# A change to a kernel

A Trainium2 kernel in raw Bass. Each change is traced through the code before it is run; then its result is given, and at the end why.

## The inputs

The reference program's inputs, by name, type and shape:

~~~text
x: float32 [8, 128, 128]
ctx_768: float32 [8, 128, 96]
mask_BxS_bf1: bool [8, 128]
mask_BxS2_bf1: bool [8, 128]
mask_BxS2_bk0: bool [8, 128]
L0_attn_Wq: float32 [128, 1024]
L0_attn_Wk: float32 [128, 1024]
L0_attn_Wv: float32 [128, 1024]
L0_attn_Wo: float32 [1024, 128]
L0_xattn_Wq: float32 [128, 512]
L0_xattn_Wk: float32 [96, 512]
L0_xattn_Wv: float32 [96, 512]
L0_xattn_Wout: float32 [512, 128]
L0_xattn_bout: float32 [128]
L0_ffn_router_w: float32 [8, 128]
L0_ffn_w1: float32 [8, 128, 512]
L0_ffn_b1: float32 [8, 512]
L0_ffn_w2: float32 [8, 512, 128]
L0_ffn_b2: float32 [8, 128]
L1_attn_Wq: float32 [16, 128, 64]
L1_attn_Wk: float32 [16, 128, 64]
L1_attn_Wv: float32 [16, 128, 64]
L1_attn_proj_w: float32 [128, 1024]
L1_attn_proj_b: float32 [128]
L1_xattn_Wq: float32 [128, 128]
L1_xattn_Wk: float32 [96, 128]
L1_xattn_Wv: float32 [96, 128]
L1_xattn_W_film_in: float32 [128, 256]
L1_xattn_b_film_in: float32 [256]
L1_xattn_W_film_out: float32 [128, 256]
L1_xattn_b_film_out: float32 [256]
L1_xattn_g_norm_in: float32 [128]
L1_xattn_b_norm_in: float32 [128]
L1_xattn_g_norm_out: float32 [128]
L1_xattn_b_norm_out: float32 [128]
L1_xattn_g_ffn: float32 [128]
L1_xattn_b_ffn: float32 [128]
L1_xattn_W1: float32 [128, 512]
L1_xattn_b1: float32 [512]
L1_xattn_W2: float32 [512, 128]
L1_xattn_b2: float32 [128]
L1_xattn_log_dt: float32 [128]
L1_xattn_A_re: float32 [128, 64]
L1_xattn_A_im: float32 [128, 64]
L1_xattn_C_re: float32 [128, 64]
L1_xattn_C_im: float32 [128, 64]
L1_xattn_D_skip: float32 [128]
L1_xattn_mod_gate: float32 []
L1_ffn_wqkv: float32 [2, 128, 1536]
L1_ffn_q_scale: float32 [2, 64]
L1_ffn_k_scale: float32 [2, 64]
L1_ffn_wo: float32 [2, 512, 128]
L1_ffn_ln_g: float32 [2, 128]
L1_ffn_ln_b: float32 [2, 128]
L1_ffn_w1: float32 [2, 128, 682]
L1_ffn_b1: float32 [2, 682]
L1_ffn_w2: float32 [2, 341, 128]
L1_ffn_b2: float32 [2, 128]
L2_attn_Wq: float32 [128, 128]
L2_attn_bq: float32 [128]
L2_attn_Wk: float32 [128, 128]
L2_attn_bk: float32 [128]
L2_attn_Wv: float32 [128, 128]
L2_attn_bv: float32 [128]
L2_attn_Wo: float32 [128, 128]
L2_attn_bo: float32 [128]
L2_attn_rel_k_emb: float32 [257, 8]
L2_attn_rel_v_emb: float32 [257, 8]
L2_xattn_Wq: float32 [128, 128]
L2_xattn_Wk: float32 [96, 128]
L2_xattn_Wv: float32 [96, 128]
L2_xattn_Wo: float32 [128, 128]
L2_ffn_gate_w: float32 [128, 8]
L2_ffn_w1: float32 [8, 128, 512]
L2_ffn_w2: float32 [8, 512, 128]
L3_attn_Wq_down: float32 [128, 1024]
L3_attn_Wk_down: float32 [128, 1024]
L3_attn_Wv_down: float32 [128, 1024]
L3_attn_Wq_up_c: float32 [64, 4]
L3_attn_Wq_up_e: float32 [64, 4]
L3_attn_Wk_up_c: float32 [64, 4]
L3_attn_Wk_up_e: float32 [64, 4]
L3_attn_Wv_up: float32 [64, 8]
L3_attn_Wc: float32 [128, 128]
L3_xattn_ln_x_g: float32 [96]
L3_xattn_ln_x_b: float32 [96]
L3_xattn_ln_l_g: float32 [128]
L3_xattn_ln_l_b: float32 [128]
L3_xattn_qn_g: float32 [64]
L3_xattn_kn_g: float32 [64]
L3_xattn_Wq: float32 [128, 128]
L3_xattn_Wkv: float32 [256, 96]
L3_xattn_Wlkv: float32 [256, 128]
L3_xattn_Wo: float32 [128, 128]
L3_xattn_bo: float32 [128]
L3_ffn_w_g: float32 [128, 8]
L3_ffn_c_fc: float32 [8, 128, 512]
L3_ffn_c_proj: float32 [8, 512, 128]
~~~

## The kernel

This version passes the check below. Parts that the changes do not touch are left out, as marked.

~~~python
import itertools
from contextlib import ExitStack
import numpy as np
import concourse.bass as bass
from concourse import mybir
LAYERS = (0, 1, 2, 3, 4, 5, 6, 7, 8, 9, 10, 11)
ALU = mybir.AluOpType
ACT = mybir.ActivationFunctionType
F32 = mybir.dt.float32
BF16 = mybir.dt.bfloat16
AX_X = mybir.AxisListType.X
ds = bass.ds
# ... lines 13 to 47 left out
class Core:
# ... lines 49 to 74 left out
    def keep_clock(self, bank, n):
        out = self.ps[bank][:, :].rearrange("p (n k) -> p n k", k=P)
        for _ in range(n):
            self.nc.tensor.matmul(out, self.ident[:, :], self.ident[:, :].unsqueeze(1).broadcast_to([P, 4, P]),
                                  start=True, stop=True)
# ... lines 80 to 116 left out
    (ones_set, x_out, biased, filled, emptied, scores, tops, shifted, turned, exped, valued, inverse, normed, added) = (
        core.count(n) for n in (
            "ones_set", "x_out", "x_biased", "bank_filled", "bank_emptied", "attn_scores", "attn_tops", "attn_shifted",
            "attn_turned", "attn_exped", "attn_valued", "attn_inverse", "attn_normed", "attn_added"))
# ... lines 121 to 303 left out
    def __init__(self, core, src=None, out=None, earlier=None):
        self.core, self.nc = core, core.nc
# ... lines 306 to 317 left out
        nc, core, half = self.nc, self.core, B // 2
# ... lines 319 to 328 left out
        core, half = self.core, B // 2
# ... lines 330 to 340 left out
        core, half = self.core, B // 2
# ... lines 342 to 351 left out
class SmallHeads:
# ... lines 353 to 355 left out
    def __init__(self, core, c, wo, more=None, o=None):
        self.core, self.nc, self.wo = core, core.nc, wo
# ... lines 358 to 426 left out
    def pe(self, pe, bias, before_scores, first_wait):
        for p in range(-2, self.STEPS + 3):
            if p == 0:
                self.core.keep_clock(*first_wait)
# ... lines 431 to 511 left out
    ones_set, keys_made, values_made, keys_out, keys_read, keys_out1, values_out, x_out, queries_made, queries_out = (
        core.count(n) for n in ("ones_set", "keys_made", "values_made", "keys_out", "keys_read",
                                                "keys_out1", "values_out", "x_out", "queries_made", "queries_out"))
# ... lines 515 to 595 left out
    (ones_set, eff_made, eff_out, x_out, made, rotated, k_summed, q_summed, keys_out, values_made, values_out) = (
        core.count(n) for n in ("ones_set", "eff_made", "eff_out", "x_out", "made", "rotated",
                                                "k_summed", "q_summed", "keys_out", "values_made", "values_out"))
# ... lines 599 to 705 left out
        self.core, self.nc, self.tag = core, core.nc, tag
# ... lines 707 to 709 left out
        self.picks, self.before = [c.take(B, 8) for _ in range(2)], [c.take(B, 8) for _ in range(2)]
# ... lines 711 to 834 left out
def mixture(core, tag, c, w1, w2, act_func, route, aside=None):
# ... lines 836 to 843 left out
    x_out, up_made, up_out, down_made, added = (core.count(n) for n in (
        "x_out", "expert_up", "expert_act", "expert_down", "expert_added"))
    loads = [core.count(f"expert_weights{s}") for s in range(2)]
    with nc.Block(tag, no_gpsimd_drain=True) as block:
# ... lines 848 to 864 left out
        def _(pe):
# ... lines 866 to 884 left out
            core.keep_clock(UP_BANKS[0], 3)
# ... lines 886 to 897 left out
            core.keep_clock(UP_BANKS[0], 1)
# ... lines 899 to 966 left out
def layer_l3_ffn(core, tag, w, w1, w2):
# ... lines 968 to 985 left out
    x_out, up_made, up_out, down_made, added, filled, emptied = (core.count(n) for n in (
        "x_out", "expert_up", "expert_act", "expert_down", "expert_added", "bank_filled", "bank_emptied"))
# ... lines 988 to 993 left out
    with nc.Block(tag, no_gpsimd_drain=True) as block:
# ... lines 995 to 1041 left out
        def _(pe):
# ... lines 1043 to 1073 left out
            core.keep_clock(UP_BANKS[0], 2)
# ... lines 1075 to 1178 left out
def layer_l0_ffn(core, tag, w, w1, w2):
# ... lines 1180 to 1199 left out
        core.count(n) for n in (
            "route_chain", "route_logits", "route_shifted", "route_exp", "route_by_token", "route_by_expert",
            "route_chosen", "route_gates", "route_picks", "route_counts", "x_out", "rows_loaded", "attn_tops",
            "attn_shifted", "attn_scores", "qk_out", "attn_projected", "attn_exped", "attn_valued", "attn_outs",
            "bank_filled", "bank_emptied", "attn_turned", "attn_added"))
# ... lines 1205 to 1208 left out
    with nc.Block(tag, no_gpsimd_drain=True) as block:
# ... lines 1210 to 1224 left out
        def _(pe):
            core.keep_clock(0, 3)
# ... lines 1227 to 1231 left out
            core.keep_clock(2, 1)
            pe.wait_ge(ready.sem, ready.at(0))
            nc.tensor.transpose(ps[1][0:64, 0:P], flat(prob), core.ident[:, :]).then_inc(turned.sem, turned.up())
            core.keep_clock(2, 2)
# ... lines 1236 to 1376 left out
    both = c.take(2 * CH, D)
# ... lines 1378 to 1385 left out
        core.count(n) for n in (
            "x_out", "keys_out1", "keys_out", "keys_made", "attn_tops", "attn_exped", "attn_turned", "qk_out",
            "exped_left", "queries_made", "queries_out", "attn_shifted", "attn_scores", "attn_inverse", "attn_normed",
            "attn_valued", "attn_outs", "attn_projected", "attn_added"))
# ... lines 1390 to 1534 left out
def layer_l1_attn(core, tag, w):
# ... lines 1536 to 1554 left out
        core.count(n) for n in (
            "ones_set", "x_out", "bank_filled", "bank_emptied", "v_stored", "v_loaded0", "v_loaded1",
            "attn_scores", "attn_tops", "attn_shifted", "attn_turned", "attn_exped", "attn_valued", "attn_inverse",
            "attn_normed", "attn_added"))
# ... lines 1559 to 1571 left out
    with nc.Block(tag, no_gpsimd_drain=True) as block:
# ... lines 1573 to 1598 left out
        def _(pe):
# ... lines 1600 to 1620 left out
            core.keep_clock(O_BANKS[0], 2)
# ... lines 1622 to 1765 left out
        super().__init__(core, out=out, earlier=earlier)
# ... lines 1767 to 1784 left out
        super().__init__(core, out=out)
        self.first, self.chained = core.count("norm_first"), core.count("chained")
    def pool(self, pool, h):
        core, tt, rows = self.core, self.nc.gpsimd.tensor_tensor, slice(B // 2 * h, B // 2 * (h + 1))
# ... lines 1789 to 1798 left out
def layer_l3_xattn(core, tag, w):
# ... lines 1800 to 1804 left out
    wo, bo = w.take(D), w.take(D)
    gx, bx, gl, bl, gq, gk = (w.take(1) for _ in range(6))
    lat, latT, cnT = c.take(B, D), c.take(B * P), c.take(B * P)
    sq, normed_keys, qk = c.take(2, BANK), c.take(B, P), c.take(4, P)
    qT, kT = c.take(B, P), c.take(B, 2 * P)
    vaug = c.take(B * 4, K + 1).rearrange("p (b n h) d -> p b n h d", b=B, n=2)
    shift, prob = c.take(2, BANK), c.take(8, P).rearrange("p (h n) t -> p h n t", h=2)
    ss, rn, power = c.take(2 * B), c.take(2 * B), c.take(2 * B)
    ss2, rn2 = c.take(8), c.take(8)
    top, inv, o, oT = c.take(2, 2), c.take(4), c.take(2, P), c.take(2, P)
    norm = NormTwice(core, lat)
    half = lambda h: slice(h * BANK, h * BANK + BANK)
    in_half = lambda h: slice(B // 2 * h, B // 2 * (h + 1))
    in_step = lambda s: slice(2 * s, 2 * s + 2)
    rows = lambda h: slice(K * h, K * h + K)
    flat = lambda ap: ap.rearrange("p a b -> p (a b)")
    by_head = lambda ap: ap.rearrange("p (n k) -> p n k", k=K)
    by_key = lambda ap: ap.rearrange("p (b k) -> p b k", b=2)
    (ones_set, context_turned, context_out, keys_made, values_made, values_out, squared, reduced, clamped, rooted,
     keys_normed, keys_turned, keys_out, x_out, biased, made, made_squared, made_reduced, made_clamped, made_rooted,
     made_normed, made_turned, queries_out, lat_values, lat_values_out, scores, tops, shifted, turned, exped, valued,
     inverse, divided, turned_out, outT, projected, added) = (
        core.count(n) for n in (
            "ones_set", "qk_turned", "keys_out1", "keys_made", "values_made", "values_out", "squared", "reduced",
            "summed", "rooted", "united", "turned_half", "keys_out", "x_out", "x_biased", "qk_made", "made_squared",
            "made_reduced", "made_clamped", "made_rooted", "added_half", "keys_read", "queries_out", "queries_made",
            "qk_out", "attn_scores", "attn_tops", "attn_shifted", "attn_turned", "attn_exped", "attn_valued",
            "attn_inverse", "attn_normed", "attn_turned_out", "attn_outT", "attn_projected", "attn_added"))
    TURNS = range(-2, STEPS + 1)
    with nc.Block(tag, no_gpsimd_drain=True) as block:
        @block.gpsimd
        def _(pool):
            nc.gpsimd.memset(vaug[:, :, :, :, K:K + 1], 1.0).then_inc(ones_set.sem, ones_set.up())
            nc.gpsimd.memset(power, -0.5).then_inc(ones_set.sem, ones_set.up())
            for h in range(2):
                norm.pool(pool, h)
            pool.wait_ge(ones_set.sem, ones_set.at(1))
            pool.wait_ge(clamped.sem, clamped.at(0))
            nc.gpsimd.tensor_tensor(rn, ss, power, ALU.pow).then_inc(rooted.sem, rooted.up())
            pool.wait_ge(*core.w_loaded[tag])
            for s in range(STEPS):
                pool.wait_ge(made_clamped.sem, made_clamped.at(s))
                nc.gpsimd.tensor_tensor(rn2, ss2, power[:, 0:8], ALU.pow).then_inc(made_rooted.sem, made_rooted.up())
                if s < 2:
                    pool.wait_ge(norm.xn.sem, norm.batch(norm.xn, B - 1))
                    xs = core.x[:, in_half(s), :]
                    nc.gpsimd.tensor_tensor(xs, xs, bo.unsqueeze(1).broadcast_to([P, B // 2, D]), ALU.add) \
                        .then_inc(biased.sem, biased.up())
        @block.tensor
        def _(pe):
            for n in range(2):
                for b in range(B // 2 * n, B // 2 * (n + 1)):
                    t = nc.tensor.transpose(ps[n][0:CTX, b % 4 * P:(b % 4 + 1) * P], core.ctxk[:, b, :], core.ident[:, :])
                t.then_inc(context_turned.sem, context_turned.up())
            pe.wait_ge(*core.w_loaded[tag])
            for n in range(2):
                pe.wait_ge(context_out.sem, context_out.at(n))
                for first, weight, count in ((2, wkc, keys_made), (4, wvc, values_made)):
                    for b in range(B // 2 * n, B // 2 * (n + 1)):
                        t = nc.tensor.matmul(ps[first + n][:, b % 4 * P:(b % 4 + 1) * P], cnT[0:CTX, b * P:(b + 1) * P],
                                             weight[0:CTX, :], start=True, stop=True)
                    t.then_inc(count.sem, count.up())
            for h in range(2):
                norm.pe(pe, h, 6 + h)
            def make(s):
                if s == 0:
                    pe.wait_ge(values_out.sem, values_out.at(1))
                if s % 2 == 0:
                    pe.wait_ge(x_out.sem, x_out.at(s // 2))
                if s > 0:
                    pe.wait_ge(made_normed.sem, made_normed.at(s - 1))
                for b in range(2 * s, 2 * s + 2):
                    t = nc.tensor.matmul(ps[4][:, b % 2 * 2 * P:(b % 2 + 1) * 2 * P], latT[:, b * P:(b + 1) * P], wqk,
                                         start=True, stop=True)
                t.then_inc(made.sem, made.up())
            def make_values(s):
                if s > 0:
                    pe.wait_ge(queries_out.sem, queries_out.at(2 * (s - 1) + 1))
                for b in range(2 * s, 2 * s + 2):
                    t = nc.tensor.matmul(ps[5][:, b % 2 * P:(b % 2 + 1) * P], latT[:, b * P:(b + 1) * P], wvl,
# ... lines 1885 to 1891 stand in the diff
                    pe.wait_ge(keys_out.sem, keys_out.at(1))
                    if s > 0:
                        pe.wait_ge(shifted.sem, shifted.at(2 * (s - 1) + 1))
                    for h in range(H):
                        nc.tensor.matmul(ps[h][:, :], core.ones_bf[0:1, :],
                                         flat(core.lat_key_bias[0:1, 2 * s:2 * s + 2, :]), start=True, stop=False)
                    for b in range(2 * s, 2 * s + 2):
                        for h in range(H):
                            t = nc.tensor.matmul(ps[h][:, b % 2 * 2 * P:(b % 2 + 1) * 2 * P], qT[rows(h), b, :],
                                                 kT[rows(h), b, :], start=False, stop=(b % 2 == 1))
                            if b % 2 == 1:
                                t.then_inc(scores.sem, scores.up())
                if 0 <= s + 1 < STEPS:
                    pe.wait_ge(made_normed.sem, made_normed.at(s + 1))
                    pe.wait_ge(lat_values_out.sem, lat_values_out.at(s + 1))
                    for i in range(4):
                        t = nc.tensor.transpose(ps[5][:, i * P:(i + 1) * P], qk[:, i, :], core.ident[:, :])
                    t.then_inc(made_turned.sem, made_turned.up())
                if 0 <= s + 2 < STEPS:
                    make(s + 2)
                if s == -1:
                    pe.wait_ge(keys_normed.sem, keys_normed.at(1))
                    for n in range(2):
                        for b in range(B // 2 * n, B // 2 * (n + 1)):
                            t = nc.tensor.transpose(ps[n][:, b % 4 * P:(b % 4 + 1) * P], normed_keys[:, b, :], core.ident[:, :])
                        t.then_inc(keys_turned.sem, keys_turned.up())
                if 0 <= s - 1 < STEPS:
                    pe.wait_ge(divided.sem, divided.at(s - 1))
                    if s >= 2:
                        pe.wait_ge(added.sem, added.at(s - 2))
                    for i in range(2):
                        t = nc.tensor.transpose(ps[7][:, i * P:(i + 1) * P], o[:, i, :], core.ident[:, :])
                    t.then_inc(turned_out.sem, turned_out.up())
                if 0 <= s < STEPS:
                    for h in range(H):
                        pe.wait_ge(shifted.sem, shifted.at(2 * s + h))
                        if s > 0:
                            pe.wait_ge(exped.sem, exped.at(2 * (s - 1) + h))
                        else:
                            pe.wait_ge(keys_normed.sem, keys_normed.at(1))
                        for i in range(4):
                            t = nc.tensor.transpose(ps[2 + h][:, i * P:(i + 1) * P], shift[:, h, i * P:(i + 1) * P],
                                                    core.ident[:, :])
                        t.then_inc(turned.sem, turned.up())
                if 0 <= s + 2 < STEPS:
                    make_values(s + 2)
                if 0 <= s - 1 < STEPS:
                    pe.wait_ge(outT.sem, outT.at(s - 1))
                    for i in range(2):
                        t = nc.tensor.matmul(ps[7][:, (2 + i) * P:(3 + i) * P], oT[:, i, :], wo, start=True, stop=True)
                    t.then_inc(projected.sem, projected.up())
                if 0 <= s < STEPS:
                    if s > 0:
                        pe.wait_ge(divided.sem, divided.at(s - 1))
                    pe.wait_ge(lat_values_out.sem, lat_values_out.at(s))
                    for h in range(H):
                        pe.wait_ge(exped.sem, exped.at(2 * s + h))
                        for i in range(2):
                            for n in range(2):
                                t = nc.tensor.matmul(ps[6][:, (2 * i + h) * (K + 1):(2 * i + h + 1) * (K + 1)],
                                                     prob[:, h, 2 * i + n, :], vaug[:, 2 * s + i, n, h, :],
                                                     start=(n == 0), stop=(n == 1))
                    t.then_inc(valued.sem, valued.up())
        @block.scalar
        def _(act):
            core.load_table(ACT.Exp)
            act.wait_ge(*core.w_loaded[tag])
            for n in range(2):
                act.wait_ge(context_turned.sem, context_turned.at(n))
                nc.scalar.activation(cnT[0:CTX, half(n)], ps[n][0:CTX, :], ACT.Identity, bias=bx[0:CTX], scale=gx[0:CTX]) \
                    .then_inc(context_out.sem, context_out.up())
            for n in range(2):
                act.wait_ge(keys_made.sem, keys_made.at(n))
                nc.scalar.activation(sq[:, n, :], ps[2 + n][:, :], ACT.Square).then_inc(squared.sem, squared.up())
            act.wait_ge(ones_set.sem, ones_set.at(0))
            for n in range(2):
                act.wait_ge(values_made.sem, values_made.at(n))
                nc.scalar.copy(vaug[:, in_half(n), 0, :, 0:K],
                               ps[4 + n][:, :].rearrange("p (b h k) -> p b h k", b=4, h=2)) \
                    .then_inc(values_out.sem, values_out.up())
            for h in range(2):
# ... lines 1973 to 2070 left out
def layer_l2_attn(core, tag, w):
# ... lines 2072 to 2094 left out
        core.count(n) for n in ("attn_differed", "masked_out", "masked_dve", "keys_out1", "moved"))
# ... lines 2096 to 2098 left out
        core.count(n) for n in ("ones_set", "x_out", "queries_made", "keys_made", "values_made",
                                "queries_out", "keys_read", "keys_out", "values_out", "rel_made", "rel_out_act",
                                "rel_out_dve", "x_biased", "relv_made", "relv_act", "relv_dve", "relv_back",
                                "relv_inverse", "relv_normed", "relv_summed"))
    half = lambda h: slice(h * BANK, h * BANK + BANK)
    with nc.Block(tag, no_gpsimd_drain=True) as block:
# ... lines 2105 to 2125 left out
        def _(pe):
            pe.wait_ge(*core.w_loaded[tag])
            core.keep_clock(2, 3)
# ... lines 2129 to 2315 left out
def layer_l1_ffn(core, tag, w):
# ... lines 2317 to 2352 left out
        core.count(n) for n in (
            "ones_set", "x_biased", "x_turned", "keys_out1", "x_out", "qk_made", "squared", "values_made", "values_out",
            "reduced", "summed", "rooted", "united", "turned_half", "added_half", "qk_turned", "qk_out", "attn_scores",
            "attn_tops", "attn_shifted", "attn_turned", "attn_exped", "attn_valued", "attn_inverse", "attn_normed",
            "attn_turned_out", "attn_outT", "attn_projected", "attn_added", "made_turned", "keys_out", "shift_dve",
            "made_reduced", "made_clamped", "made_rooted", "made_normed", "gated_up", "gated_gelu", "gated_gate",
# ... lines 2359 to 2361 left out
    with nc.Block(tag, no_gpsimd_drain=True) as block:
# ... lines 2363 to 2418 left out
        def _(pe):
# ... lines 2420 to 2532 left out
            core.keep_clock(X_BANK[0][0], 2)
# ... lines 2534 to 2848 left out
    N, R, S = SSM, TAPS, SEGMENTS
# ... lines 2850 to 2932 left out
        core.count(n) for n in (
            "ones_set", "keys_made", "keys_out", "values_made", "values_out", "x_out", "queries_made", "queries_out",
            "chained", "inputs_ready", "attn_scores", "qk_out", "attn_tops", "removed", "negated", "attn_exped",
            "exped_left", "kept", "differed", "attn_inverse", "attn_turned", "mean_out",
            "attn_valued", "attn_outs", "attn_projected", "film_out", "inputs_modulated", "taps_stored", "rows_loaded",
            "outputs_modulated"))
# ... lines 2939 to 3170 left out
    (convolved, copied, turned, modulated, shifted, x_biased, x_out, up, gelu, down, added) = (
        core.count(n) for n in (
            "attn_scores", "qk_out", "attn_turned", "attn_tops", "attn_shifted", "x_biased", "x_out",
            "attn_projected", "attn_exped", "attn_valued", "attn_added"))
# ... lines 3175 to 3522 left out
~~~

## The check

Each version is built for the chip and then run in the instruction-level simulator with its race detector on. The run must end, and the outputs must be finite and agree with the reference within bounds. A version can fail by a data race, a semaphore race, a deadlock, NaN or inf, wrong values, a read of memory that it has not written, or a refusal by the build. The simulator fills memory that was never written with NaN and refuses most reads of bytes that still belong to an earlier tile.

## Change 1, to the kernel above

~~~diff
--- before.py
+++ after.py
@@ -1885,7 +1885,7 @@
                                          start=True, stop=True)
                 t.then_inc(lat_values.sem, lat_values.up())
             for s in TURNS:
-                if s == 0:
+                if s == -1:
                     core.keep_clock(7, 3)
                 if 0 <= s < STEPS:
                     pe.wait_ge(queries_out.sem, queries_out.at(2 * s + 1))
~~~

### Trace

1. The diff has one hunk, inside the tensor block of `layer_l3_xattn`. The guard of `core.keep_clock(7, 3)` changes from `s == 0` to `s == -1`. It touches PSUM bank 7 and reads `core.ident`. No semaphore, shape, tile or index changes, and the call still runs once.

2. What the call does: three times `nc.tensor.matmul(out, self.ident[:, :], ..., start=True, stop=True)`, where `out` is all of `ps[7]`. Each writes 4 x 128 = 512 fp32 columns on 128 partitions, the full 2 KiB bank. It has no wait and no `then_inc`. Operands and output are the same as before, so legality and memory space do not change.

3. Who else uses bank 7? Before the turns, `norm.pe(pe, h, 6 + h)` runs for h = 0 and 1, with banks 6 and 7. In the turns, the first use is at s = 1: `ps[7][:, i * P:(i + 1) * P]` takes the transposes of `o`, and `ps[7][:, (2 + i) * P:(3 + i) * P]` takes the projection. Both come after s = 0 as well as after s = -1, on the same queue.

4. Could the move harm the later transposes or projection? At s = 1 the transposes overwrite columns 0 to 255 and the projection starts with `start=True` on columns 256 to 511. TensorE matmuls complete in program order, as the Trainium skill's page "TensorE: Matmul & The Clock Gate" states. The filler values are gone before any reader. That side closes.

5. What about the earlier use, by the norm with h = 1? `norm.pe(pe, 1, 7)` leaves its result in bank 7, and another engine evacuates it into the second half of `latT`, counted by `x_out`. The body of that evacuation is left out. The printed lines `if s % 2 == 0: pe.wait_ge(x_out.sem, x_out.at(s // 2))` show two counts: `x_out.at(0)` for batches 0 to 3 and `x_out.at(1)` for 4 to 7, the halves `norm.pe` puts in banks 6 and 7.

6. Waits met by PE before the new place. Turn s = -2: the score branch is off; s + 1 = -1 is off; s + 2 = 0 calls `make(0)`. That waits `values_out.at(1)` and `x_out.at(0)`, skips `made_normed`, and issues two matmuls into bank 4. `make_values(0)` skips its `queries_out` wait and issues two matmuls into bank 5. Turn s = -1 then begins with the three writes to bank 7.

7. Does any of those waits imply `x_out.at(1)`? `values_out.at(1)` is raised by ScalarE copies of `ps[4 + n]`, printed before the `for h in range(2):` loop that follows. `x_out.at(0)` covers bank 6 only. Waits before the turns (`w_loaded`, `context_out`, those within `norm.pe`) precede or accompany the fill of bank 7 by PE itself, so none can witness a read of that fill. The evacuation of half 1 is unordered with the filler.

8. The old place, s = 0, for contrast. Turn s = -1 has passed `made_normed.at(0)`, `lat_values_out.at(0)`, `keys_normed.at(1)` and, in `make_values(1)`, `queries_out.at(1)`. If the engine that evacuates bank 7 does so ahead of its step work, those later counts carry the read of bank 7. The explicit `x_out.at(1)` comes only in `make(2)` of turn 0, after the old call too, so the old order rested on those transitive waits. All of them now stand behind the moved call.

9. Can time close the gap? After `x_out.at(0)` PE has only four short matmuls before the filler, while the other engine still has a whole-bank read of half 1 to do. The PSUM page of the Trainium skill says a TensorE write and an engine read on one bank and quadrant at once raise a collision, with no stalling by hardware. An overwrite before the read would also put identity values into `latT`.

10. Deadlock: the call waits on nothing and raises nothing, so every count keeps its order. Semaphore values are the same. Both close.

11. Weighing: the one fault is PE writing bank 7 at s = -1 against the `x_out` number 1 read of bank 7, with only `x_out.at(0)` awaited. A race detector should see it before wrong values are compared. The remaining doubt is the unprinted body of the norm. The forecast is a data race.

Verdict before the run: it fails with a data race (chance of passing: 7 in 100).

### Result

The version failed with a data race.

~~~text
PsumBankConflict: PSUM bank conflict (core 0): PE WRITE(bank7) and the earlier Activation READ(bank7) both use PSUM bank 7, partitions 0-31, and nothing orders them: the earlier instruction is Activation instruction #959 and engine PE is only synchronized with Activation instructions through #958.
Prior Instruction I-13531 : ACT Activation wait:S[norm_turned]>=24 out=[dt.float32@scratch_set+1536:[[25088, 128], [1, 512]]] in=[dt.float32@bank7_set:[[512, 128], [1, 512]], dt.float32@weights0_set+899:[[7680, 128], [1, 1]], dt.float32@weights0_set+898:[[7680, 128], [1, 1]], 0] func=ActivationFunctionType.Identity  update:S[x_out]++1
Current Instruction I-13299 :  PE Matmult out=[dt.float32@bank7_set:[[512, 128], [1, 512]]] in=[dt.float32@ident_set:[[128, 128], [0, 4], [1, 128]], dt.float32@ident_set:[[128, 128], [1, 128]]] start_tensor_calc=True stop_tensor_calc=True tile_size=(128, 128) tile_position=(0, 0) 
~~~

## Trying a fix

Step 7 found this fault: the filler `Matmult` writes bank 7 while Activation #959, the read that raises `x_out`, is unordered; PE is synchronized only through #958. The repair must await `x_out.at(1)` before the filler, keeping it at s = -1.

~~~diff
--- before.py
+++ after.py
@@ -1887,4 +1887,5 @@
             for s in TURNS:
                 if s == -1:
+                    pe.wait_ge(x_out.sem, x_out.at(1))
                     core.keep_clock(7, 3)
                 if 0 <= s < STEPS:
~~~

The wait counts the increment attached to Activation #959 itself, so the read of bank 7 is finished before PE overwrites it. The risk is a deadlock, should ACT need later PE work first. It does not: #959 waits for `norm_turned`, likely raised in `norm.pe`, and PE has already issued that. The later wait in `make(2)` becomes redundant and harmless. No count or space changes, so a pass is expected. Chance of passing: 95 in 100.

The patched version passed the check.

The pass confirms that awaiting `x_out.at(1)` orders the filler behind the read and brings no deadlock; the patched version was not run on a chip. It cures the fault and keeps the call at s = -1. It gives up the overlap of the filler with that read, and the PE work behind it waits too. That `norm.pe` raises `norm_turned` was a guess at left-out lines. Bank 6, likely emptied under `x_out.at(0)`, was another place to mend, untried.

## Why change 1 failed

The rule is in the message and in the Trainium skill's PSUM page: two engines on one bank and quadrant at once raise a collision, unarbitrated, so a semaphore has to order them. `core.keep_clock` brings no wait of its own.

Before the change, the waits of turn -1 on `made_normed`, `lat_values_out`, `keys_normed` and `queries_out` stood in front of the call; likely one of these ordered PE behind the read. On hardware the read could return wrong data whenever the two overlap, or take the filler's values if the write comes first; this was not run.

The trace in hindsight. The forecast was right. Steps 6 and 7 decided it: the only `x_out` wait before the moved call is `x_out.at(0)`. Step 5 assumed of left-out lines that another engine, which it did not name, empties bank 7 under `x_out`; the message settles this, naming ScalarE. Step 8's account of the old order also leans on unprinted lines, conditionally; the passing original supports it without naming which count carries the order. That the read goes into the second half of `latT` in step 5 fits the `+1536` offset but is not fixed by it. Step 7 also took the waits inside `norm.pe`, which is left out, to say nothing of this read; the message's "only synchronized with Activation instructions through #958" bears that out. Step 9's timing was an estimate, and the verdict did not need it. Its "identity values" is loose: the message shows scale and bias operands on the read, so the filler's values would be scaled and shifted before they were stored.

To carry over. When a filler matmul without waits is moved earlier, list the waits PE has passed at the new place and check that one of them covers, directly or through other counts, the last access by another engine to the bank it overwrites; here the wait on the other half's count did not.
